# Finer-grained hand-offs at the two ends of the kernel: batch 0's layer-norm statistics in halves, and per-bank release of the down-projection output

A Trainium2 kernel in raw Bass, reviewed for correctness before it was run.

## The reference

~~~python
import numpy as np
import jax
import jax.numpy as jnp
def _softmax(x, axis=-1):
    return jax.nn.softmax(x, axis=axis)
def _gelu(x):
    return jax.nn.gelu(x, approximate=True)
def _silu(x):
    return jax.nn.silu(x)
def _sigmoid(x):
    return jax.nn.sigmoid(x)
def _layernorm(x, axis=-1, eps=1e-05):
    m = jnp.mean(x, axis=axis, keepdims=True)
    v = jnp.var(x, axis=axis, keepdims=True)
    return (x - m) / jnp.sqrt(v + eps)
def _scatter_add(tgt, idx, src, axis=0):
    return tgt.at[idx].add(src)
def _segment_sum(src, seg, n):
    return jax.ops.segment_sum(src, seg, n)
kernel_name = 'mk_seq_preln_d1_jaxref_r4_4589a2'
def setup_inputs(seed: int=0):
    np.random.seed(seed)
    _w = jnp.asarray
    def _L0_attn_setup():
        import jax, jax.numpy as jnp
        import numpy as np
        B, T, D = (1, 512, 512)
        H, DK, DV, M = (16, 64, 128, 64)
        KEY_DIM, VALUE_DIM = (H * DK, H * DV)
        EPS = 1e-05
        CLAMP_MIN, CLAMP_MAX = (-32.0, 32.0)
        XAVIER_GAIN = 2.0 ** (-2.5)
        def _chunk_abc(q, k, v, s):
            scale = q.shape[-1] ** (-0.5)
            z = jax.lax.cumlogsumexp(s, axis=2)
            g = jnp.exp(jnp.concatenate([z[:, :, :1], z[:, :, :-1]], axis=2) - z)
            p = jnp.exp(s - z)
            tfirst = lambda x: jnp.moveaxis(x, 2, 0)
            qT, kT, vT, pT, gT = map(tfirst, (q * scale, k, v, p, g))
            b, h = (q.shape[0], q.shape[1])
            hk0 = jnp.zeros((b, h, q.shape[-1], s.shape[-1]), q.dtype)
            def step_k(hk, x):
                q_t, k_t, p_t, g_t = x
                hk = hk * g_t[:, :, None, :] + k_t[..., None] * p_t[:, :, None, :]
                return (hk, jnp.einsum('bhk,bhkm->bhm', q_t, hk))
            _, okT = jax.lax.scan(step_k, hk0, (qT, kT, pT, gT))
            pvT = jax.nn.softmax(okT, axis=-1)
            hv0 = jnp.zeros((b, h, s.shape[-1], v.shape[-1]), q.dtype)
            def step_v(hv, x):
                pv_t, v_t, p_t, g_t = x
                hv = hv * g_t[..., None] + p_t[..., None] * v_t[:, :, None, :]
                return (hv, jnp.einsum('bhm,bhmv->bhv', pv_t, hv))
            _, ovT = jax.lax.scan(step_v, hv0, (pvT, vT, pT, gT))
            return jnp.moveaxis(ovT, 0, 2)
        key = jax.random.key(seed)
        ks = jax.random.split(key, 8)
        def w(k, fan_in, fan_out):
            std = XAVIER_GAIN * np.sqrt(2.0 / (fan_in + fan_out))
            return jax.random.normal(k, (fan_in, fan_out), jnp.float32) * std
        return {'hidden_states': jax.random.normal(ks[0], (B, T, D), jnp.float32), 'Wq': w(ks[1], D, KEY_DIM), 'Wk': w(ks[2], D, KEY_DIM), 'Wv': w(ks[3], D, VALUE_DIM), 'Wg': w(ks[4], D, VALUE_DIM), 'Ws': w(ks[5], D, H * M), 'Wo': w(ks[6], VALUE_DIM, D), 'g_norm_weight': jnp.ones((DV,), jnp.float32)}
    _L0_attn_in = _L0_attn_setup()
    def _L0_ffn_setup():
        import jax, jax.numpy as jnp
        import numpy as np
        B, S, H, I = (1, 64, 512, 1536)
        def _quantized_matmul(x, w, scale):
            wq = w.astype(jnp.float8_e4m3fn).astype(x.dtype)
            y = jnp.einsum('bsi,io->bso', x, wq)
            return y * scale
        key = jax.random.key(seed)
        ks = jax.random.split(key, 7)
        return {'x': jax.random.normal(ks[0], (B, S, H), dtype=jnp.float32), 'gate_w': jax.random.normal(ks[1], (H, I), dtype=jnp.float32) * 0.02, 'up_w': jax.random.normal(ks[2], (H, I), dtype=jnp.float32) * 0.02, 'down_w': jax.random.normal(ks[3], (I, H), dtype=jnp.float32) * 0.02, 'gate_scale': jax.random.uniform(ks[4], (I,), dtype=jnp.float32, minval=0.5, maxval=1.5), 'up_scale': jax.random.uniform(ks[5], (I,), dtype=jnp.float32, minval=0.5, maxval=1.5), 'down_scale': jax.random.uniform(ks[6], (H,), dtype=jnp.float32, minval=0.5, maxval=1.5)}
    _L0_ffn_in = _L0_ffn_setup()
    _d = {'L0_attn_hidden_states': _L0_attn_in['hidden_states'], 'L0_attn_Wq': _L0_attn_in['Wq'], 'L0_attn_Wk': _L0_attn_in['Wk'], 'L0_attn_Wv': _L0_attn_in['Wv'], 'L0_attn_Wg': _L0_attn_in['Wg'], 'L0_attn_Ws': _L0_attn_in['Ws'], 'L0_attn_Wo': _L0_attn_in['Wo'], 'L0_attn_g_norm_weight': _L0_attn_in['g_norm_weight'], 'L0_ffn_gate_w': _L0_ffn_in['gate_w'], 'L0_ffn_up_w': _L0_ffn_in['up_w'], 'L0_ffn_down_w': _L0_ffn_in['down_w'], 'L0_ffn_gate_scale': _L0_ffn_in['gate_scale'], 'L0_ffn_up_scale': _L0_ffn_in['up_scale'], 'L0_ffn_down_scale': _L0_ffn_in['down_scale']}
    _x0 = _d['L0_attn_hidden_states']
    _d['L0_attn_hidden_states'] = jax.random.normal(jax.random.fold_in(jax.random.key(seed), 1), (4, 512, 512), dtype=_x0.dtype)
    del _x0
    return _d
def reference(L0_attn_hidden_states, L0_attn_Wq, L0_attn_Wk, L0_attn_Wv, L0_attn_Wg, L0_attn_Ws, L0_attn_Wo, L0_attn_g_norm_weight, L0_ffn_gate_w, L0_ffn_up_w, L0_ffn_down_w, L0_ffn_gate_scale, L0_ffn_up_scale, L0_ffn_down_scale):
    def _L0_attn_ref(hidden_states, Wq, Wk, Wv, Wg, Ws, Wo, g_norm_weight):
        import jax, jax.numpy as jnp
        import numpy as np
        B, T, D = (1, 512, 512)
        H, DK, DV, M = (16, 64, 128, 64)
        KEY_DIM, VALUE_DIM = (H * DK, H * DV)
        EPS = 1e-05
        CLAMP_MIN, CLAMP_MAX = (-32.0, 32.0)
        XAVIER_GAIN = 2.0 ** (-2.5)
        def _chunk_abc(q, k, v, s):
            scale = q.shape[-1] ** (-0.5)
            z = jax.lax.cumlogsumexp(s, axis=2)
            g = jnp.exp(jnp.concatenate([z[:, :, :1], z[:, :, :-1]], axis=2) - z)
            p = jnp.exp(s - z)
            tfirst = lambda x: jnp.moveaxis(x, 2, 0)
            qT, kT, vT, pT, gT = map(tfirst, (q * scale, k, v, p, g))
            b, h = (q.shape[0], q.shape[1])
            hk0 = jnp.zeros((b, h, q.shape[-1], s.shape[-1]), q.dtype)
            def step_k(hk, x):
                q_t, k_t, p_t, g_t = x
                hk = hk * g_t[:, :, None, :] + k_t[..., None] * p_t[:, :, None, :]
                return (hk, jnp.einsum('bhk,bhkm->bhm', q_t, hk))
            _, okT = jax.lax.scan(step_k, hk0, (qT, kT, pT, gT))
            pvT = jax.nn.softmax(okT, axis=-1)
            hv0 = jnp.zeros((b, h, s.shape[-1], v.shape[-1]), q.dtype)
            def step_v(hv, x):
                pv_t, v_t, p_t, g_t = x
                hv = hv * g_t[..., None] + p_t[..., None] * v_t[:, :, None, :]
                return (hv, jnp.einsum('bhm,bhmv->bhv', pv_t, hv))
            _, ovT = jax.lax.scan(step_v, hv0, (pvT, vT, pT, gT))
            return jnp.moveaxis(ovT, 0, 2)
        b, t, _ = hidden_states.shape
        to_heads = lambda x, d: jnp.transpose(x.reshape(b, t, H, d), (0, 2, 1, 3))
        q = to_heads(hidden_states @ Wq, DK)
        k = to_heads(hidden_states @ Wk, DK)
        v = to_heads(hidden_states @ Wv, DV)
        s = jnp.clip(to_heads(hidden_states @ Ws, M), CLAMP_MIN, CLAMP_MAX)
        o = jnp.transpose(_chunk_abc(q, k, v, s), (0, 2, 1, 3))
        g = (hidden_states @ Wg).reshape(b, t, H, DV)
        o = o * jax.lax.rsqrt(jnp.mean(jnp.square(o), axis=-1, keepdims=True) + EPS) * g_norm_weight
        o = o * (g * jax.nn.sigmoid(g))
        return o.reshape(b, t, VALUE_DIM) @ Wo
    def _L0_ffn_ref(x, gate_w, up_w, down_w, gate_scale, up_scale, down_scale):
        import jax, jax.numpy as jnp
        import numpy as np
        B, S, H, I = (1, 64, 512, 1536)
        def _quantized_matmul(x, w, scale):
            wq = w.astype(jnp.float8_e4m3fn).astype(x.dtype)
            y = jnp.einsum('bsi,io->bso', x, wq)
            return y * scale
        gate = jax.nn.silu(_quantized_matmul(x, gate_w, gate_scale))
        up = _quantized_matmul(x, up_w, up_scale)
        fuse = gate * up
        return _quantized_matmul(fuse, down_w, down_scale)
    x = L0_attn_hidden_states
    x = x + _L0_attn_ref(_layernorm(x, axis=-1), L0_attn_Wq, L0_attn_Wk, L0_attn_Wv, L0_attn_Wg, L0_attn_Ws, L0_attn_Wo, L0_attn_g_norm_weight)
    x = x + _L0_ffn_ref(_layernorm(x, axis=-1), L0_ffn_gate_w, L0_ffn_up_w, L0_ffn_down_w, L0_ffn_gate_scale, L0_ffn_up_scale, L0_ffn_down_scale)
    return x
_drawn_inputs = setup_inputs
def setup_inputs(seed=0):
    import zlib
    import numpy as np
    out = dict(_drawn_inputs(seed))
    spreads = {'L0_attn_g_norm_weight': (1.0, 0.6)}
    factors = {'L0_attn_Wq': 8.0,
     'L0_attn_Wk': 8.0,
     'L0_attn_Wv': 4.799,
     'L0_attn_Wg': 4.776,
     'L0_attn_Ws': 8.0,
     'L0_attn_Wo': 4.773}
    for name, (base, spread) in spreads.items():
        noise = np.random.default_rng([zlib.crc32(name.encode()), seed]).standard_normal(out[name].shape)
        drawn = base * np.exp(spread * noise) if base else spread * noise
        out[name] = jnp.asarray(drawn.astype(out[name].dtype))
    for name, factor in factors.items():
        out[name] = (out[name] * factor).astype(out[name].dtype)
    return out
~~~

## The kernel before

This version passed the check below.

Parts that the change does not touch are left out, as marked.

~~~python
from contextlib import ExitStack
import concourse.bass as bass
from concourse import mybir
from concourse.alu_op_type import AluOpType as ALU
F32 = mybir.dt.float32
F32R = mybir.dt.float32r
I32 = mybir.dt.int32
ACT = mybir.ActivationFunctionType
AX = mybir.AxisListType
P = 128
B, T, D = 4, 512, 512
H, DK, DV, M = 16, 64, 128, 64
F = 1536
KT = D // P
CH = T // P
PAIRS = H // 2
UNITS = PAIRS * B
TILES = B * CH
FT = F // P
EPS = 1e-5
CLAMP = 32.0
SCALE = DK ** -0.5
FP8_MAX = 448.0
FP8_MIN_NORMAL = 2.0 ** -6
ROUNDER = 1.5 * 2.0 ** 20
HUGE = 3.0e38
Q8_STEPS = 8
QF = D * F // P
QC = 212
QC0 = QF - QC * (UNITS - B)
assert 0 < QC0 <= QC
EARLY = 4
ST, VG0, QT, VG1, KTJ, VG2, VG3 = range(7)
JOBS = 7
def gsa_swiglu(nc, x, Wq, Wk, Wv, Wg, Ws, Wo, gnorm, gate_w, up_w, down_w, gate_s, up_s, down_s, out):
    fp8_scratch = nc.dram_tensor("fp8_weights", (3, P, QF), F32, kind="Internal").ap()
    flat = [w.rearrange("a b -> (a b)").rearrange("(p c) -> p c", p=P) for w in (gate_w, up_w, down_w)]
    top = ExitStack()
    with top:
        def sb(name, shape, dt=F32, ctx=top):
            return ctx.enter_context(nc.sbuf_tensor(name, shape, dt))
        def sem(name):
            return top.enter_context(nc.semaphore(name))
        y = sb("y", [P, TILES, D])
        ident = sb("ident", [P, P])
        bank = [top.enter_context(nc.psum_tensor(f"bank{i}", [P, 512], F32)) for i in range(8)]
        xh, xl = (sb(n, [P, KT, B * T], F32R) for n in ("xT_hi", "xT_lo"))
        vgh, vgl = (sb(n, [P, KT, 2 * 2 * DV], F32R) for n in ("wvg_hi", "wvg_lo"))
        neg_half = sb("neg_half", [P, 2 * CH])
        mx, sm = sb("slot_max", [P, 2 * CH]), sb("slot_sum", [P, 2 * CH])
        last_mv, last_sd = mx[:, :].rearrange("p (t s) -> p t s", s=2), sm[:, 0:CH]
        gs, us = sb("gate_scale", [P, FT]), sb("up_scale", [P, FT])
        s_early = [sem("early_gate_loaded"), sem("early_up_loaded")]
        s_gu = sem("gate_up_done")
        shared = (y, ident, bank, xh, xl, vgh, vgl, neg_half, mx, sm, last_mv, last_sd, gs, us,
                  s_early, s_gu)
        attention(nc, sb, sem, x, Wq, Wk, Wv, Wg, Ws, Wo, gnorm, flat, gate_s, up_s, fp8_scratch, shared)
        feed_forward(nc, sb, sem, fp8_scratch, down_s, out, shared)
def gate_up_columns(scratch, k_tiles, f0, f1):
    return scratch.rearrange("p c -> (p c)").rearrange("(k q n) -> q k n", k=k_tiles, q=P)[:, :, f0 * P:f1 * P]
def gate_up_product(pe, dst, w, at, xh, xl, b):
    for k in range(KT):
        for part in (xh, xl):
            mm = pe.matmul(dst[:, :], w[:, k, at:at + P], part[:, k, bass.ds(b * T, T)],
                           start=(k == 0 and part is xh), stop=(k == KT - 1 and part is xl))
    return mm
def norm_stats(dve, y, b, stats, mv, sd, s_step, s_var, ready=None):
    for c in range(CH):
        if ready:
            dve.wait_ge(*ready[c])
        st = dve.bn_stats(stats[:, c, :], y[:, CH * b + c, :])
    st.then_inc(s_step[0], 1)
    norm_aggregate(dve, stats, mv, sd, s_step, s_var)
def norm_aggregate(dve, stats, mv, sd, s_step, s_var):
    dve.wait_ge(s_step[0], s_step[1] + 1)
    for c in range(CH):
        st = dve.bn_aggr(mv[:, c, :], stats[:, c, :])
    st.then_inc(s_step[0], 1)
    dve.wait_ge(s_step[0], s_step[1] + 2)
    dve.tensor_scalar(sd, mv[:, :, 1], EPS, None, ALU.add).then_inc(s_var, 1)
def attention(nc, sb_top, sem, x, Wq, Wk, Wv, Wg, Ws, Wo, gnorm, flat, gate_s, up_s, fp8_scratch, shared):
    y, ident, bank, xh, xl, vgh, vgl, neg_half, mx, sm, last_mv, last_sd, gs, us, s_early, s_gu = shared
    PJ, A, (T0, T1, T2, T3) = bank[0:2], bank[2:4], bank[4:8]
    with ExitStack() as ctx:
        def sb(name, shape, dt=F32):
            return sb_top(name, shape, dt, ctx)
        wh = {n: sb(f"w{n}_hi", [P, KT, P], F32R) for n in "sqk"}
        wl = {n: sb(f"w{n}_lo", [P, KT, P], F32R) for n in "sqk"}
        woh, wol = (sb(n, [P, 2, D], F32R) for n in ("wo_hi", "wo_lo"))
        stage = sb("stage", [P, D])
        stage_vg = sb("stage_vg", [P, KT, 4 * DV])
        qT, kT = sb("qT", [P, T]), sb("kT", [P, T])
        k_tok, e_tok, c_inv = (sb(n, [P, CH, P]) for n in ("k_tok", "e_tok", "c_inv"))
        eT = [sb(f"eT{i}", [P, T]) for i in range(2)]
        cT = [sb(f"cT{i}", [P, T]) for i in range(2)]
# ... lines 96 to 113 left out
        def norm_tile(t):
            return (eT[0][:, :], cT[0][:, :])[t % 2] if t in (2 * CH + 2, 2 * CH + 3) else xn2[t % 2]
        stats = [q8_flat[:, D + 24 * b:D + 24 * (b + 1)].rearrange("p (t s) -> p t s", s=6) for b in range(B)]
        mv = [q8t_flat[:, D + 8 * b:D + 8 * (b + 1)].rearrange("p (t s) -> p t s", s=2) for b in range(B)]
        sd = [q8t_flat[:, D + 32 + CH * b:D + 32 + CH * (b + 1)] for b in range(B)]
        s_const = sem("const_ready")
        s_x0, s_x = [sem(f"x0_loaded{c}") for c in range(CH)], [None] + [sem(f"x_loaded{b}") for b in range(1, B)]
        s_fp8_out = sem("fp8_stored")
        s_gn, s_sc = sem("gnorm_loaded"), sem("gate_up_scales_loaded")
        s_hgs = sem("half_gate_scale_ready")
        s_last_var = sem("last_var_ready")
        s_mv, s_var = sem("ln_stats_step"), sem("ln_var_ready")
        s_n, s_ntr = sem("n_ready"), sem("n_transposed")
        s_nh, s_nl = sem("nT_hi_ready"), sem("nT_lo_ready")
        s_sd = sem("ln_sd_ready")
        s_neg = sem("exponent_ready")
        s_zero, s_gnh = sem("states_zeroed"), sem("half_gnorm_ready")
# ... lines 131 to 157 left out
        def tokens_after(j):
            b = {VG0: 1, VG1: 2, VG2: 3}.get(j, B)
            return range(CH * b, min(CH * (b + 1), TILES))
        def token_tile(t):
            if t % 4 < 2:
                return o[:, 2 * (t % 4):2 * (t % 4) + 2, :].rearrange("p a d -> p (a d)")
            return aT[:, t % 4 - 2, :, :].rearrange("p c t -> p (c t)")
        def split_next(i, tail):
            return i == 2 and not tail, i in (0, B)
        @block.sync
        def _(sp):
            def load_x(b):
                if b == 0:
                    for c in range(CH):
                        sp.dma_start(y[:, c, :], x[0, P * c:P * (c + 1), :]).then_inc(s_x0[c], 16)
                    return
                sp.dma_start(y[:, CH * b:CH * (b + 1), :],
                             x[b].rearrange("(c p) d -> p c d", p=P)).then_inc(s_x[b], 16)
            load_x(0)
            sp.dma_start(half_gn[:, :], gnorm.rearrange("(p a) -> p a", a=1)).then_inc(s_gn, 16)
# ... lines 178 to 216 left out
            with nc.allow_non_contiguous_dma(reason="per-feature scales, once"):
                for tile, scale in ((gs, gate_s), (us, up_s)):
                    sp.dma_start(tile[:, :], scale.rearrange("(f p) -> p f", p=P)).then_inc(s_sc, 16)
            load_o(0, 0)
            load_q8(0)
# ... lines 222 to 242 left out
        def _(pe):
# ... lines 244 to 310 left out
            def out_product(u, pair_ready, banks=A):
# ... lines 312 to 315 left out
                for c, dst in enumerate((T2, banks[0], banks[1], T0)):
# ... lines 317 to 319 left out
                    product3(dst[:, :], [(oh[:, a, cols], ol[:, a, cols], woh[:, a, :], wol[:, a, :])
                                         for a in range(2)]).then_inc(s_y, 1)
            def unit(u, i, last=False, tail=False):
                par = i % 2
                first = isinstance(u, int) and u == 0
# ... lines 325 to 382 left out
                if tail and i >= 2:
                    pe.wait_ge(s_nl, CH * (i - 2) + (2 if last else CH))
                for c in range(CH - 1):
                    dst = (T1[:, 0:256], T1[:, 256:512], T3[:, 0:256])[c]
# ... lines 387 to 442 left out
            def early_product(f, n):
                pe.wait_ge(s_early[n], 16)
                mm = gate_up_product(pe, bank[2 * f + n], (vgh, vgl)[n], f * P, xh, xl, 0)
                if n:
                    mm.then_inc(s_gu, 1)
            def norm_transposes(b, tiles, banks):
                for c, dst in zip(tiles, banks):
                    t = CH * b + c
# ... lines 451 to 488 left out
        def _(act):
# ... lines 490 to 500 left out
            def split_o(pair, a):
                act.wait_ge(s_stage, (pair * 5 + 4 + a) * 16)
                act.activation(stage[:, :], stage[:, :], ACT.Copy, scale=half_gn[:, 0:1]).then_inc(s_wos, 1)
                act.wait_ge(s_wos, pair * 2 + a + 1)
                copy(woh[:, a, :], stage[:, :]).then_inc(s_wh, 1)
            def evac(j, u, i):
# ... lines 507 to 522 left out
                else:
# ... lines 524 to 527 left out
                    if not (first and c == 0):
                        act.wait_ge(s_g, u * CH + c)
                    act.activation(th[:, :], src[:, 2 * DV:4 * DV], ACT.Tanh, scale=0.5).then_inc(s_th, 1)
            def norm_hi(b, tiles, banks):
                for c, src in zip(tiles, banks):
                    t = CH * b + c
# ... lines 534 to 536 left out
            def out_hi(u, banks=A):
                for a in range(2):
                    act.wait_ge(s_tro, 2 * u + a + 1)
                    copy(oh[:, a, :], banks[a][:, :]).then_inc(s_oh, 1)
            def unit(u, i, last=False, tail=False):
                first = isinstance(u, int) and u == 0
                nu, ni = u + 1, i + 1
# ... lines 544 to 581 left out
                if outputs:
                    if not first:
                        act.wait_ge(s_y, CH * u)
                    split_o(0 if first else h_of[0] + 1, 0)
                if not last:
                    evac(KTJ, nu, ni)
# ... lines 588 to 591 left out
                if outputs:
                    split_o(0 if first else h_of[0] + 1, 1)
                if not first:
                    act.wait_ge(s_tro, 2 * u)
# ... lines 596 to 643 left out
        def _(pool):
            pool.memset(ident[:, :], 1.0).then_inc(s_const, 1)
            pool.wait_ge(s_const, 1)
            pool.affine_select(out=ident[:, :], in_=ident[:, :], compare_op=ALU.is_equal, fill=0.0, base=0,
                               pattern=[[1, P]], channel_multiplier=-1).then_inc(s_const, 1)
            pool.memset(tri[:, :], 1.0).then_inc(s_const, 1)
            pool.memset(neg_half[:, :], -0.5).then_inc(s_neg, 1)
            pool.wait_ge(s_neg, 1)
            pool.wait_ge(s_const, 3)
            pool.affine_select(out=tri[:, :], in_=tri[:, :], compare_op=ALU.is_ge, fill=0.0, base=0,
                               pattern=[[1, P]], channel_multiplier=-1).then_inc(s_const, 1)
            def lo(n, w_lo, w_hi, w):
                pool.wait_ge(s_wh, n)
                pool.tensor_tensor(w_lo, w, w_hi.bitcast(F32), ALU.subtract).then_inc(s_wl, 1)
            def lo_w(n, pair):
                name = "sqk"[n]
                lo(pair * 5 + n + 1, wl[name][:, :, :], wh[name][:, :, :],
                   stage[:, :].rearrange("p (k n) -> p k n", k=KT))
            def lo_vg(pair, k):
                pool.wait_ge(s_vgh, pair * KT + k + 1)
                pool.tensor_tensor(vgl[:, k, :], stage_vg[:, k, :], vgh[:, k, :].bitcast(F32), ALU.subtract
                                   ).then_inc(s_vgl2, 1)
            def unit(u, i, last=False, tail=False):
                projections, outputs = split_next(i, tail)
                first = isinstance(u, int) and u == 0
                if not first:
                    rsqrt(u - 1)
                if i == 3 and not tail:
                    pool.wait_ge(s_job, u * JOBS + VG3 + 1)
                    for k in range(2, KT):
                        lo_vg(h_of[0] + 1, k)
                if projections:
                    for n in range(3):
                        lo_w(n, h_of[0] + 1)
                if outputs:
                    pair = 0 if first else h_of[0] + 1
                    for a in range(2):
                        if not first:
                            pool.wait_ge(s_y, CH * u)
                        lo(pair * 5 + 4 + a, wol[:, a, :], woh[:, a, :], stage[:, :])
            def norm_rsqrt(b, n):
                pool.wait_ge(s_var, n + 1)
                pool.tensor_tensor(sd[b], sd[b], neg_half[:, 0:CH], ALU.pow).then_inc(s_sd, 1)
            def rsqrt(u):
                pool.wait_ge(s_ms, u + 1)
                pool.tensor_tensor(rstd[:, :], ssq[:, :], neg_half[:, :], ALU.pow).then_inc(s_rstd, 1)
            h_of = [0]
            norm_rsqrt(0, 0)
            lo_w(0, 0)
            for k in range(2, KT):
                lo_vg(0, k)
            norm_rsqrt(1, 1)
            lo_w(1, 0)
            norm_rsqrt(2, 2)
            lo_w(2, 0)
            norm_rsqrt(3, 3)
            unit(0, 0)
            with pool.Fori(0, PAIRS - 1) as h:
                h_of[0] = h
                for i in range(1, B + 1):
                    unit(h * B + i, i)
            for i in range(1, B):
                unit((PAIRS - 1) * B + i, i, last=(i == B - 1), tail=True)
                norm_rsqrt(i - 1, B + i - 1)
            rsqrt(UNITS - 1)
            pool.wait_ge(s_last_var, 1)
            pool.tensor_tensor(last_sd, last_sd, neg_half[:, 0:CH], ALU.pow)
        @block.vector
        def _(dve):
            tri4 = tri[:, :].rearrange("p (c t) -> p c t", c=1).broadcast_to([P, CH, P])
            def lo(dst, src, hi):
                return dve.tensor_tensor(dst, src, hi.bitcast(F32), ALU.subtract)
            def lo_vg(pair, k):
                dve.wait_ge(s_vgh, pair * KT + k + 1)
                lo(vgl[:, k, :], stage_vg[:, k, :], vgh[:, k, :]).then_inc(s_vgl, 1)
            def clip(u, i):
                dve.wait_ge(s_job, u * JOBS + ST + 1)
                if not isinstance(u, int) or u >= 2:
                    dve.wait_ge(s_b, u - 1)
                dve.tensor_scalar(eT[i % 2][:, :], PJ[(JOBS * i + ST) % 2][:, :], -CLAMP, CLAMP,
                                  ALU.max, ALU.min).then_inc(s_clip, 1)
            def sums(u, i):
                dve.wait_ge(s_e, u + 1)
                if not isinstance(u, int) or u >= 2:
                    dve.wait_ge(s_trc, u - 1)
                dve.tensor_tensor_scan(cT[i % 2][:, :], eT[i % 2][:, :], eT[i % 2][:, :], 0.0, ALU.add,
                                       ALU.bypass).then_inc(s_scan, 1)
                dve.wait_ge(s_scan, u + 1)
                dve.reciprocal(cT[i % 2][:, :], cT[i % 2][:, :]).then_inc(s_cinv, 1)
            def gate(c, u, i):
# ... lines 734 to 736 left out
                dve.scalar_tensor_tensor(out=g[i % 2][:, c, :], in0=th[:, :], scalar=1.0,
                                         in1=PJ[(JOBS * i + (VG0, VG1, VG2, VG3)[c]) % 2][:, 2 * DV:4 * DV],
                                         op0=ALU.add, op1=ALU.mult).then_inc(s_g, 1)
            def mask(u, s_in, s_out, used, count):
                dve.wait_ge(s_in, u + 1)
                if count is not None:
                    dve.wait_ge(used, count)
                for a in range(2):
                    dve.tensor_tensor(aT[:, a, :, :], A[a][:, :].rearrange("p (c t) -> p c t", c=CH), tri4,
                                      ALU.mult).then_inc(s_out, 1)
            def states(u, dst, width, parts, s_step):
                for c in range(CH - 1):
                    if c:
                        dve.wait_ge(s_step, u * 3 + c)
                    for a in range(2):
                        rows, cols = slice(64 * a, 64 * (a + 1)), slice(width * a, width * (a + 1))
                        src = parts(c)[rows, cols]
                        if c == 0:
                            st = dve.tensor_copy(dst[rows, c, cols], src)
                        else:
                            st = dve.tensor_tensor(dst[rows, c, cols], src, dst[rows, c - 1, cols], ALU.add)
                    st.then_inc(s_step, 1)
            def mean_square(u):
                dve.wait_ge(s_sq, 8 * (u + 1))
                dve.tensor_scalar(ssq[:, :], ssq[:, :], 1.0 / DV, EPS, ALU.mult, ALU.add).then_inc(s_ms, 1)
            def norm_gate(u, i):
                dve.wait_ge(s_rstd, u + 1)
# ... lines 764 to 768 left out
                                                      op0=ALU.mult, op1=ALU.mult)
                st.then_inc(s_og, 1)
            def out_lo(u, banks=A):
                for a in range(2):
                    dve.wait_ge(s_oh, 2 * u + a + 1)
                    lo(ol[:, a, :], banks[a][:, :], oh[:, a, :]).then_inc(s_ol, 1)
            def add_y(u, i, c, banks=A):
                dve.wait_ge(s_y, CH * u + c + 1)
                t = CH * (i % B) + c
                dve.tensor_tensor(y[:, t, :], y[:, t, :], (T2, banks[0], banks[1], T0)[c][:, :], ALU.add
                                  ).then_inc(s_ya, 1)
            def norm_statistics(b):
                dve.wait_ge(s_ya, CH * (UNITS - B + b + 1))
                if b == 0:
                    dve.wait_ge(s_fp8_out, 16 * (UNITS - B + 1))
                norm_stats(dve, y, b, stats[b], mv[b], sd[b], (s_mv, 2 * (B + b)), s_var)
            def norm_tokens(b, tiles):
                dve.wait_ge(s_sd, B + b + 1)
                for c in tiles:
                    t = CH * b + c
                    if t >= 2 and t - 2 * CH not in (2, 3):
                        dve.wait_ge(s_ntr, t - 1)
                    dve.tensor_scalar(norm_tile(t), y[:, t, :], mv[b][:, c, 0:1], sd[b][:, c:c + 1],
                                      ALU.subtract, ALU.mult).then_inc(s_n, 1)
            def norm_lo(b, tiles, banks):
                for c, src in zip(tiles, banks):
                    t = CH * b + c
                    dve.wait_ge(s_nh, t + 1)
                    cols = slice(t * P, (t + 1) * P)
                    lo(xl[:, :, cols], src[:, :].rearrange("p (k t) -> p k t", k=KT), xh[:, :, cols]
                       ).then_inc(s_nl, 1)
            def quantise(u, steps):
                n_q = QC0 if isinstance(u, int) else QC
                w, t = (q[:, :, 0:n_q] for q in (q8, q8t))
                todo = (
                    lambda: dve.tensor_scalar(t.bitcast(I32), w.bitcast(I32), 0x7F800000, None, ALU.bitwise_and),
                    lambda: dve.tensor_scalar(t, t, FP8_MIN_NORMAL, ROUNDER, ALU.max, ALU.mult),
                    lambda: dve.tensor_tensor(w, w, t, ALU.add),
                    lambda: dve.tensor_tensor(w, w, t, ALU.subtract),
                    lambda: dve.tensor_tensor(t, w, w, ALU.mult),
                    lambda: dve.tensor_scalar(t, t, FP8_MAX ** 2, FP8_MAX ** 2, ALU.max, ALU.subtract),
                    lambda: dve.tensor_scalar(t, t, HUGE, HUGE, ALU.mult, ALU.mult),
                    lambda: dve.scalar_tensor_tensor(out=w, in0=t, scalar=0.0, in1=w, op0=ALU.mult, op1=ALU.add))
                for n in range(Q8_STEPS)[steps]:
                    if n == 0:
                        dve.wait_ge(s_q8in, (u + 1) * 48)
                    else:
                        dve.wait_ge(s_q8, u * Q8_STEPS + n)
                    todo[n]().then_inc(s_q8, 1)
            def unit(u, i, last=False, tail=False):
                first = isinstance(u, int) and u == 0
                nu, ni = u + 1, i + 1
                if i == 3 and not tail:
                    dve.wait_ge(s_job, u * JOBS + VG3 + 1)
                    for k in range(2):
                        lo_vg(h_of[0] + 1, k)
                mask(u, s_a, s_am, s_o, None if first else 2 * u)
                if not first and not last:
                    norm_gate(u - 1, i - 1)
# ... lines 828 to 859 left out
                step(dve.tensor_tensor(p3, p3, mx[:, :].rearrange("p (s a) -> p s a", a=1).broadcast_to(
                    [P, 2 * CH, M]), ALU.subtract), wait=False)
                if not first:
                    out_lo(u - 1)
# ... lines 864 to 869 left out
                dve.wait_ge(s_exp, u + 1)
                step(dve.tensor_reduce(sm[:, :], p3, AX.X, ALU.add))
                step(dve.reciprocal(rs[:, :], sm[:, :]))
                step(dve.tensor_tensor(p3, p3, rs[:, :].rearrange("p (s a) -> p s a", a=1).broadcast_to(
                    [P, 2 * CH, M]), ALU.mult), wait=False)
                if not first:
                    for c in range(CH):
# ... lines 877 to 885 left out
                if not tail:
                    quantise(u, slice(0, 5))
                mask(u, s_b, s_bm, s_ok, u + 1)
                if not tail:
                    quantise(u, slice(5, Q8_STEPS))
                if tail:
                    norm_statistics(i - 1)
                if not last:
                    gate(2, nu, ni)
                if tail:
                    norm_tokens(i - 1, range(CH) if last else (0, 1))
                mean_square(u)
                if not last:
                    gate(3, nu, ni)
            def batch_3_stats(c):
                dve.wait_ge(s_ya, CH * (UNITS - 1) + c + 1)
                st = dve.bn_stats(stats[B - 1][:, c, :], y[:, CH * (B - 1) + c, :])
                if c == CH - 1:
                    st.then_inc(s_mv, 1)
            h_of = [0]
            dve.memset(hk[:, :, :], 0.0)
            dve.memset(hv[:, :, :], 0.0).then_inc(s_zero, 1)
            dve.wait_ge(s_zero, 1)
            def x_lo(t):
                dve.wait_ge(s_xh, t + 1)
                lo(xl[:, :, t * P:(t + 1) * P], bank[4 + t % 4][:, :].rearrange("p (k t) -> p k t", k=KT),
                   xh[:, :, t * P:(t + 1) * P]).then_inc(s_xl, 1)
            def token_stats(b):
                norm_stats(dve, y, b, stats[b], mv[b], sd[b], (s_mv, 2 * b), s_var,
                           [(s_x0[c] if b == 0 else s_x[b], 16) for c in range(CH)])
            def token_norm(t):
                b, c = t // CH, t % CH
                dve.wait_ge(s_sd, b + 1)
                if t >= 4:
                    dve.wait_ge(s_xtr, t - 3)
                dve.tensor_scalar(token_tile(t), y[:, t, :], mv[b][:, c, 0:1], sd[b][:, c:c + 1],
                                  ALU.subtract, ALU.mult).then_inc(s_xn, 1)
            token_stats(0)
            for t in range(CH):
                token_norm(t)
            for t in range(CH):
                x_lo(t)
            for k in range(2):
                lo_vg(0, k)
            token_stats(1)
            clip(0, 0)
            for t in range(CH, 2 * CH):
                token_norm(t)
            for b in range(1, B):
                if b + 1 < B:
                    token_stats(b + 1)
                gate(b - 1, 0, 0)
                for t in range(CH * b, CH * (b + 1)):
# ... lines 939 to 949 left out
                    unit(h * B + i, i)
            for i in range(1, B):
                unit((PAIRS - 1) * B + i, i, last=(i == B - 1), tail=True)
            norm_lo(2, (0, 1), (T0, T2))
            norm_lo(2, (2, 3), (T1, T3))
            norm_gate(UNITS - 1, B - 1)
            out_lo(UNITS - 1, (T1, T3))
            for c in range(CH):
                add_y(UNITS - 1, B - 1, c, (T1, T3))
                if c:
                    batch_3_stats(c - 1)
            batch_3_stats(CH - 1)
            dve.wait_ge(s_sc, 32)
            dve.wait_ge(s_hgs, 1)
            dve.tensor_tensor(us[:, :], us[:, :], gs[:, :], ALU.mult)
            norm_aggregate(dve, stats[B - 1], last_mv, last_sd, (s_mv, 2 * (2 * B - 1)), s_last_var)
def feed_forward(nc, sb_top, sem, fp8_scratch, down_s, out, shared):
    y, ident, bank, xh, xl, wg0, wu0, neg_half, _, _, mv, sd, hgs, gus, s_early, s_gu = shared
    Y = bank[4:8]
    NB = B - 1
    with ExitStack() as ctx:
        def sb(name, shape, dt=F32):
            return sb_top(name, shape, dt, ctx)
        wg, wu = (sb(n, [P, KT, F - EARLY * P], F32R) for n in ("w_gate", "w_up"))
        wd = sb("w_down", [P, FT, D], F32R)
        xn = sb("xn", [P, CH, D])
        ds_row = sb("down_scale", [P, D])
        th, ga = (sb(n, [P, 2, T]) for n in ("tanh_half", "gated"))
        fh, fl = (sb(n, [P, 2, T], F32R) for n in ("fuse_hi", "fuse_lo"))
        res = sb("result", [P, CH, D])
        PARTS = FT // EARLY
        s_wgu = [sem(f"gate_up_loaded{n}") for n in range(PARTS)]
        s_wd = [sem(f"down_loaded{n}") for n in range(PARTS)]
        s_ds = sem("down_scale_loaded")
        s_xn, s_xtr, s_xh, s_xl = sem("n3_ready"), sem("n3_transposed"), sem("n3T_hi_ready"), sem("n3T_lo_ready")
        s_th, s_ga, s_fu = sem("tanh2_ready"), sem("gated_ready"), sem("fuse_ready")
        s_fh, s_fl, s_dn = sem("fuse_hi_ready"), sem("fuse_lo_ready"), sem("down_done")
        s_ys, s_res, s_out = sem("y_scaled"), sem("result_ready"), sem("result_stored")
        block = ctx.enter_context(nc.Block())
        def blocks(eng, tokens):
            tokens(0, first=True)
            with eng.Fori(1, B - 1) as b:
                tokens(b)
            tokens(B - 1, last=True)
        @block.sync
        def _(sp):
            down = fp8_scratch[2].rearrange("p c -> (p c)").rearrange("(k q n) -> q k n", k=FT, q=P)
            for n in range(PARTS):
                f0, f1 = n * EARLY, (n + 1) * EARLY
                if n:
                    for m, w in enumerate((wg, wu)):
                        sp.dma_start(w[:, :, (f0 - EARLY) * P:(f1 - EARLY) * P].bitcast(F32),
                                     gate_up_columns(fp8_scratch[m], KT, f0, f1)).then_inc(s_wgu[n], 16)
                sp.dma_start(wd[:, f0:f1, :].bitcast(F32), down[:, f0:f1, :]).then_inc(s_wd[n], 16)
                if n == 0:
                    sp.dma_start(ds_row[:, :], down_s.rearrange("(a n) -> a n", a=1).broadcast_to([P, D])
                                 ).then_inc(s_ds, 16)
            with sp.Fori(0, B) as b:
                for c in range(CH):
# ... lines 1009 to 1013 left out
        def _(pe):
            def gate_up(b, f, first):
                pe.wait_ge(s_fu, b * FT + f - 1)
                if first and f % EARLY == 0:
                    pe.wait_ge(s_wgu[f // EARLY], 32)
                at = (f if f < EARLY else f - EARLY) * P
                for n, w in enumerate((wg0, wu0) if f < EARLY else (wg, wu)):
                    mm = gate_up_product(pe, bank[2 * (f % 2) + n], w, at, xh, xl, b)
                mm.then_inc(s_gu, 1)
            def tokens(b, first=False, last=False):
                for f in range(FT):
                    if first and f == 0:
                        for c in range(CH):
# ... lines 1027 to 1030 left out
                            mm.then_inc(s_xtr, 1)
                    if f + 2 < FT:
                        gate_up(b, f + 2, first)
                    elif not last:
                        gate_up(b + 1, f + 2 - FT, False)
                    if first and f == 0:
                        pe.wait_ge(s_xl, CH)
                    pe.wait_ge(s_fh, b * FT + f + 1)
                    pe.wait_ge(s_fl, b * FT + f + 1)
                    if first and f % EARLY == 0:
                        pe.wait_ge(s_wd[f // EARLY], 16)
                    for c in range(CH):
                        if f == 0 and not first:
                            pe.wait_ge(s_ys, (b - 1) * CH + c + 1)
                        for part in (fh, fl):
                            mm = pe.matmul(Y[c][:, :], part[:, f % 2, c * P:(c + 1) * P], wd[:, f, :],
                                           start=(f == 0 and part is fh), stop=(f == FT - 1 and part is fl))
                    mm.then_inc(s_dn, 1)
            blocks(pe, tokens)
        @block.scalar
        def _(act):
            def feature(b, f, early):
                act.wait_ge(s_gu, b * FT + f + 1)
                if not early:
                    act.wait_ge(s_ga, b * FT + f - 1)
                act.activation(th[:, f % 2, :], bank[2 * (f % 2)][:, :], ACT.Tanh, scale=hgs[:, f:f + 1]
                               ).then_inc(s_th, 1)
                act.wait_ge(s_fu, b * FT + f + 1)
                if not early:
                    act.wait_ge(s_dn, b * FT + f - 1)
                act.activation(fh[:, f % 2, :], ga[:, f % 2, :], ACT.Copy).then_inc(s_fh, 1)
            def tokens(b, first=False, last=False):
                for f in range(FT):
                    feature(b, f, first and f < 2)
                    if first and f == 0:
# ... lines 1066 to 1073 left out
        def _(dve):
            for c in range(CH):
                dve.tensor_scalar(xn[:, c, :], y[:, NB * CH + c, :], mv[:, c, 0:1], sd[:, c:c + 1],
                                  ALU.subtract, ALU.mult).then_inc(s_xn, 1)
            def fuse(b, f, early):
                dve.wait_ge(s_th, b * FT + f + 1)
                if not early:
                    dve.wait_ge(s_fl, b * FT + f - 1)
                    dve.wait_ge(s_fh, b * FT + f - 1)
                dve.scalar_tensor_tensor(out=ga[:, f % 2, :], in0=th[:, f % 2, :], scalar=1.0,
                                         in1=bank[2 * (f % 2)][:, :], op0=ALU.add, op1=ALU.mult
                                         ).then_inc(s_ga, 1)
                dve.wait_ge(s_ga, b * FT + f + 1)
                dve.scalar_tensor_tensor(out=ga[:, f % 2, :], in0=ga[:, f % 2, :], scalar=gus[:, f:f + 1],
                                         in1=bank[2 * (f % 2) + 1][:, :], op0=ALU.mult, op1=ALU.mult
                                         ).then_inc(s_fu, 1)
                dve.wait_ge(s_fh, b * FT + f + 1)
                dve.tensor_tensor(fl[:, f % 2, :], ga[:, f % 2, :], fh[:, f % 2, :].bitcast(F32),
                                  ALU.subtract).then_inc(s_fl, 1)
            def scale(b, first):
                dve.wait_ge(s_dn, b * FT + FT)
                if first:
                    dve.wait_ge(s_ds, 16)
                for c in range(CH):
                    if not first:
                        dve.wait_ge(s_out, b * 16 * CH)
                    dve.tensor_tensor(res[:, c, :], Y[c][:, :], ds_row[:, :], ALU.mult).then_inc(s_ys, 1)
            def residual(b, first):
                for c in range(CH):
                    dve.wait_ge(s_ys, b * CH + c + 1)
                    dve.tensor_tensor(res[:, c, :], res[:, c, :],
                                      y[:, c, :] if first else y[:, bass.ds(b * CH + c, 1), :].rearrange(
                                          "p a d -> p (a d)"), ALU.add).then_inc(s_res, 1)
            def tokens(b, first=False, last=False):
                for f in range(2, FT):
                    fuse(b, f, False)
                if not last:
                    fuse(b + 1, 0, False)
                scale(b, first)
                if not last:
                    fuse(b + 1, 1, False)
                residual(b, first)
            fuse(0, 0, True)
            for c in range(CH):
                dve.wait_ge(s_xh, c + 1)
                cols = slice((NB * CH + c) * P, (NB * CH + c + 1) * P)
                dve.tensor_tensor(xl[:, :, cols], Y[c][:, :].rearrange("p (k t) -> p k t", k=KT),
                                  xh[:, :, cols].bitcast(F32), ALU.subtract).then_inc(s_xl, 1)
            fuse(0, 1, True)
            blocks(dve, tokens)
_INS = ["L0_attn_hidden_states", "L0_attn_Wq", "L0_attn_Wk", "L0_attn_Wv", "L0_attn_Wg", "L0_attn_Ws",
        "L0_attn_Wo", "L0_attn_g_norm_weight", "L0_ffn_gate_w", "L0_ffn_up_w", "L0_ffn_down_w",
        "L0_ffn_gate_scale", "L0_ffn_up_scale", "L0_ffn_down_scale"]
def kernel(**inputs):
    import numpy as _np
    import concourse.bacc as _bacc
    from concourse import mybir as _mybir
    from concourse.bass_utils import run_bass_kernel_spmd as _run
    nc = _bacc.Bacc("TRN2", target_bir_lowering=False, num_devices=1)
    arrays, args = {}, []
    for name in _INS:
        a = _np.ascontiguousarray(inputs[name])
        arrays[f"in_{name}"] = a
        args.append(nc.dram_tensor(f"in_{name}", a.shape, _mybir.dt.from_np(a.dtype), kind="ExternalInput").ap())
    args.append(nc.dram_tensor("out_0", (B, T, D), F32, kind="ExternalOutput").ap())
    gsa_swiglu(nc, *args)
    r = _run(nc, [arrays], core_ids=[0])
    return r.results[0]["out_0"]
~~~

## The change

The change shortens the kernel's start and its end. Batch 0's mean and variance are computed in two halves of two token tiles, so GpSimd can start the first inverse square roots while the later tiles of x are still arriving; every later count on `s_mv`, `s_var` and `s_sd` moves up to match. In the feed-forward part a new semaphore, `s_bank`, announces each of the first three output banks as its last matmul ends, so VectorE need not wait for all four. In the last batch scaling and residual alternate tile by tile, so each result tile can be stored while the next is finished.

~~~diff
--- before.py
+++ after.py
@@ -63,22 +63,23 @@
         for part in (xh, xl):
             mm = pe.matmul(dst[:, :], w[:, k, at:at + P], part[:, k, bass.ds(b * T, T)],
                            start=(k == 0 and part is xh), stop=(k == KT - 1 and part is xl))
     return mm
-def norm_stats(dve, y, b, stats, mv, sd, s_step, s_var, ready=None):
-    for c in range(CH):
+def norm_stats(dve, y, b, stats, mv, sd, s_step, s_var, ready=None, tiles=range(CH)):
+    for c in tiles:
         if ready:
             dve.wait_ge(*ready[c])
         st = dve.bn_stats(stats[:, c, :], y[:, CH * b + c, :])
     st.then_inc(s_step[0], 1)
-    norm_aggregate(dve, stats, mv, sd, s_step, s_var)
-def norm_aggregate(dve, stats, mv, sd, s_step, s_var):
+    norm_aggregate(dve, stats, mv, sd, s_step, s_var, tiles)
+def norm_aggregate(dve, stats, mv, sd, s_step, s_var, tiles=range(CH)):
     dve.wait_ge(s_step[0], s_step[1] + 1)
-    for c in range(CH):
+    for c in tiles:
         st = dve.bn_aggr(mv[:, c, :], stats[:, c, :])
     st.then_inc(s_step[0], 1)
     dve.wait_ge(s_step[0], s_step[1] + 2)
-    dve.tensor_scalar(sd, mv[:, :, 1], EPS, None, ALU.add).then_inc(s_var, 1)
+    cols = slice(tiles[0], tiles[-1] + 1)
+    dve.tensor_scalar(sd[:, cols], mv[:, cols, 1], EPS, None, ALU.add).then_inc(s_var, 1)
 def attention(nc, sb_top, sem, x, Wq, Wk, Wv, Wg, Ws, Wo, gnorm, flat, gate_s, up_s, fp8_scratch, shared):
     y, ident, bank, xh, xl, vgh, vgl, neg_half, mx, sm, last_mv, last_sd, gs, us, s_early, s_gu = shared
     PJ, A, (T0, T1, T2, T3) = bank[0:2], bank[2:4], bank[4:8]
     with ExitStack() as ctx:
@@ -680,32 +681,33 @@
                     for a in range(2):
                         if not first:
                             pool.wait_ge(s_y, CH * u)
                         lo(pair * 5 + 4 + a, wol[:, a, :], woh[:, a, :], stage[:, :])
-            def norm_rsqrt(b, n):
+            def norm_rsqrt(b, n, cols=slice(0, CH)):
                 pool.wait_ge(s_var, n + 1)
-                pool.tensor_tensor(sd[b], sd[b], neg_half[:, 0:CH], ALU.pow).then_inc(s_sd, 1)
+                pool.tensor_tensor(sd[b][:, cols], sd[b][:, cols], neg_half[:, cols], ALU.pow).then_inc(s_sd, 1)
             def rsqrt(u):
                 pool.wait_ge(s_ms, u + 1)
                 pool.tensor_tensor(rstd[:, :], ssq[:, :], neg_half[:, :], ALU.pow).then_inc(s_rstd, 1)
             h_of = [0]
-            norm_rsqrt(0, 0)
+            norm_rsqrt(0, 0, slice(0, 2))
+            norm_rsqrt(0, 1, slice(2, CH))
             lo_w(0, 0)
             for k in range(2, KT):
                 lo_vg(0, k)
-            norm_rsqrt(1, 1)
+            norm_rsqrt(1, 2)
             lo_w(1, 0)
-            norm_rsqrt(2, 2)
+            norm_rsqrt(2, 3)
             lo_w(2, 0)
-            norm_rsqrt(3, 3)
+            norm_rsqrt(3, 4)
             unit(0, 0)
             with pool.Fori(0, PAIRS - 1) as h:
                 h_of[0] = h
                 for i in range(1, B + 1):
                     unit(h * B + i, i)
             for i in range(1, B):
                 unit((PAIRS - 1) * B + i, i, last=(i == B - 1), tail=True)
-                norm_rsqrt(i - 1, B + i - 1)
+                norm_rsqrt(i - 1, B + i)
             rsqrt(UNITS - 1)
             pool.wait_ge(s_last_var, 1)
             pool.tensor_tensor(last_sd, last_sd, neg_half[:, 0:CH], ALU.pow)
         @block.vector
@@ -780,11 +782,11 @@
             def norm_statistics(b):
                 dve.wait_ge(s_ya, CH * (UNITS - B + b + 1))
                 if b == 0:
                     dve.wait_ge(s_fp8_out, 16 * (UNITS - B + 1))
-                norm_stats(dve, y, b, stats[b], mv[b], sd[b], (s_mv, 2 * (B + b)), s_var)
+                norm_stats(dve, y, b, stats[b], mv[b], sd[b], (s_mv, 2 * (B + b + 1)), s_var)
             def norm_tokens(b, tiles):
-                dve.wait_ge(s_sd, B + b + 1)
+                dve.wait_ge(s_sd, B + b + 2)
                 for c in tiles:
                     t = CH * b + c
                     if t >= 2 and t - 2 * CH not in (2, 3):
                         dve.wait_ge(s_ntr, t - 1)
@@ -910,18 +912,19 @@
                 dve.wait_ge(s_xh, t + 1)
                 lo(xl[:, :, t * P:(t + 1) * P], bank[4 + t % 4][:, :].rearrange("p (k t) -> p k t", k=KT),
                    xh[:, :, t * P:(t + 1) * P]).then_inc(s_xl, 1)
             def token_stats(b):
-                norm_stats(dve, y, b, stats[b], mv[b], sd[b], (s_mv, 2 * b), s_var,
-                           [(s_x0[c] if b == 0 else s_x[b], 16) for c in range(CH)])
+                norm_stats(dve, y, b, stats[b], mv[b], sd[b], (s_mv, 2 * (b + 1)), s_var, CH * [(s_x[b], 16)])
             def token_norm(t):
                 b, c = t // CH, t % CH
-                dve.wait_ge(s_sd, b + 1)
+                dve.wait_ge(s_sd, b + 2 if t >= 2 else 1)
                 if t >= 4:
                     dve.wait_ge(s_xtr, t - 3)
                 dve.tensor_scalar(token_tile(t), y[:, t, :], mv[b][:, c, 0:1], sd[b][:, c:c + 1],
                                   ALU.subtract, ALU.mult).then_inc(s_xn, 1)
-            token_stats(0)
+            for n in range(2):
+                norm_stats(dve, y, 0, stats[0], mv[0], sd[0], (s_mv, 2 * n), s_var, [(s, 16) for s in s_x0],
+                           range(2 * n, 2 * n + 2))
             for t in range(CH):
                 token_norm(t)
             for t in range(CH):
                 x_lo(t)
@@ -961,9 +964,9 @@
             batch_3_stats(CH - 1)
             dve.wait_ge(s_sc, 32)
             dve.wait_ge(s_hgs, 1)
             dve.tensor_tensor(us[:, :], us[:, :], gs[:, :], ALU.mult)
-            norm_aggregate(dve, stats[B - 1], last_mv, last_sd, (s_mv, 2 * (2 * B - 1)), s_last_var)
+            norm_aggregate(dve, stats[B - 1], last_mv, last_sd, (s_mv, 4 * B), s_last_var)
 def feed_forward(nc, sb_top, sem, fp8_scratch, down_s, out, shared):
     y, ident, bank, xh, xl, wg0, wu0, neg_half, _, _, mv, sd, hgs, gus, s_early, s_gu = shared
     Y = bank[4:8]
     NB = B - 1
@@ -983,8 +986,9 @@
         s_ds = sem("down_scale_loaded")
         s_xn, s_xtr, s_xh, s_xl = sem("n3_ready"), sem("n3_transposed"), sem("n3T_hi_ready"), sem("n3T_lo_ready")
         s_th, s_ga, s_fu = sem("tanh2_ready"), sem("gated_ready"), sem("fuse_ready")
         s_fh, s_fl, s_dn = sem("fuse_hi_ready"), sem("fuse_lo_ready"), sem("down_done")
+        s_bank = sem("output_bank_done")
         s_ys, s_res, s_out = sem("y_scaled"), sem("result_ready"), sem("result_stored")
         block = ctx.enter_context(nc.Block())
         def blocks(eng, tokens):
             tokens(0, first=True)
@@ -1044,8 +1048,10 @@
                             pe.wait_ge(s_ys, (b - 1) * CH + c + 1)
                         for part in (fh, fl):
                             mm = pe.matmul(Y[c][:, :], part[:, f % 2, c * P:(c + 1) * P], wd[:, f, :],
                                            start=(f == 0 and part is fh), stop=(f == FT - 1 and part is fl))
+                        if c + 1 < CH and f == FT - 1:
+                            mm.then_inc(s_bank, 1)
                     mm.then_inc(s_dn, 1)
             blocks(pe, tokens)
         @block.scalar
         def _(act):
@@ -1089,30 +1095,36 @@
                                          ).then_inc(s_fu, 1)
                 dve.wait_ge(s_fh, b * FT + f + 1)
                 dve.tensor_tensor(fl[:, f % 2, :], ga[:, f % 2, :], fh[:, f % 2, :].bitcast(F32),
                                   ALU.subtract).then_inc(s_fl, 1)
-            def scale(b, first):
-                dve.wait_ge(s_dn, b * FT + FT)
-                if first:
-                    dve.wait_ge(s_ds, 16)
-                for c in range(CH):
+            def scale(b, first, tiles=range(CH)):
+                for c in tiles:
+                    if c + 1 < CH:
+                        dve.wait_ge(s_bank, b * (CH - 1) + c + 1)
+                    else:
+                        dve.wait_ge(s_dn, b * FT + FT)
+                    if first:
+                        dve.wait_ge(s_ds, 16)
                     if not first:
                         dve.wait_ge(s_out, b * 16 * CH)
                     dve.tensor_tensor(res[:, c, :], Y[c][:, :], ds_row[:, :], ALU.mult).then_inc(s_ys, 1)
-            def residual(b, first):
-                for c in range(CH):
+            def residual(b, first, tiles=range(CH)):
+                for c in tiles:
                     dve.wait_ge(s_ys, b * CH + c + 1)
                     dve.tensor_tensor(res[:, c, :], res[:, c, :],
                                       y[:, c, :] if first else y[:, bass.ds(b * CH + c, 1), :].rearrange(
                                           "p a d -> p (a d)"), ALU.add).then_inc(s_res, 1)
             def tokens(b, first=False, last=False):
                 for f in range(2, FT):
                     fuse(b, f, False)
-                if not last:
-                    fuse(b + 1, 0, False)
+                if last:
+                    for c in range(CH):
+                        scale(b, first, (c,))
+                        residual(b, first, (c,))
+                    return
+                fuse(b + 1, 0, False)
                 scale(b, first)
-                if not last:
-                    fuse(b + 1, 1, False)
+                fuse(b + 1, 1, False)
                 residual(b, first)
             fuse(0, 0, True)
             for c in range(CH):
                 dve.wait_ge(s_xh, c + 1)
~~~

## The check

The check is the build for the chip, then a run in the instruction-level simulator with its race detector on. The run must end, and the outputs must be finite and agree with the reference within bounds. The ways it can end:

A. it passes
B. a data race: two accesses to the same memory (SBUF, PSUM or DRAM) that nothing orders, a PSUM bank conflict among them
C. a semaphore race: a wait that different increments can meet, or an increment or clear that is not ordered with a wait and can change what the wait sees
D. deadlock or hang: instructions wait on each other for ever, whether the build finds the cycle, the simulator stops, or the run times out
E. NaN or inf turns up in an output or on the way
F. wrong values: finite, but they differ from the reference by more than the check allows
G. a read of memory that was never written or still holds another tile's data, or an access out of bounds
H. the build refuses the kernel: no space, an operand or instruction that the hardware rules do not allow, or a check of the builder such as low-precision accumulation
I. the chip stops the program with an error

## The review, before the run

The riskiest part is the renumbering of three shared semaphores, so those counts come first.

**`s_mv` (VectorE only).** Each `norm_stats` adds 2.
- The halves of batch 0 use bases 0 and 2. Batches 1 to 3 use `2 * (b + 1)` = 4, 6, 8, which leaves 10.
- The tail uses `2 * (B + b + 1)` = 10, 12, 14, which leaves 16.
- `batch_3_stats` adds 1, and the final `norm_aggregate` has base `4 * B` = 16. It waits for 17, then 18. All agree.

**`s_var` (VectorE to GpSimd).**
- The prologue increments it five times. GpSimd waits for 1, 2, 3, 4, 5 through n = 0 to 4.
- In the tail `norm_rsqrt(i - 1, B + i)` waits for 6, 7, 8, which are the sixth to eighth increments. The last batch still uses `s_last_var`.

**`s_sd` (GpSimd to VectorE).**
- Values 1 and 2 are the halves; batch b is b + 2.
- `b + 2 if t >= 2 else 1` gives 1 for tiles 0 and 1, 2 for tiles 2 and 3, then 3, 4, 5.
- The tail waits for `B + b + 2` = 6, 7, 8. Correct.
- Each of the three semaphores has one incrementing engine, so no wait has two possible sources.

**Memory of the halves.** GpSimd raises `sd[0][:, 0:2]` to its power while VectorE may write `sd[0][:, 2:4]`, `mv` and `stats` of tiles 2 and 3. These are disjoint columns. `mv[:, cols, 1]`, `sd[:, cols]` and `neg_half[:, cols]` all have shape [P, 2]. `s_x[0]` is None, but `token_stats` now runs only for b ≥ 1, and the halves index `s_x0[c]`.

**Aliasing.** `stats` lies in the buffer that `load_q8(0)` fills; its guard is not among the lines shown. A guard counted on `s_mv`, `s_var` or `s_sd` would now fire one batch early. The shown `s_xn` increments keep their counts, so a guard on those would be unaffected. This remains a residual risk.

**`s_bank`.** PE increments it for c = 0, 1, 2 at `f == FT - 1`, on the matmul with stop set: three per batch. VectorE waits for `b * (CH - 1) + c + 1`, and tile 3 keeps `s_dn` at `b * FT + FT`. No matmul carries both increments. Matmuls complete in order, so the last one covers its accumulation chain.

**PSUM banks.** VectorE may read `Y[0]` while PE writes `Y[1]` to `Y[3]`. The Trainium skill's PSUM page says collisions are per bank and quadrant, and these are different banks. PE's next write to `Y[c]` still waits on `s_ys`, whose order and count are unchanged.

**Deadlock.** `fuse(b + 1, 0)` still precedes `scale`, so PE can issue `gate_up(b + 1, 2)`. The last batch has no next fuse, and PE skips its next `gate_up` there. No new cycle appears.

**`res` and `s_out`, the place that deserves the least trust.** In the last batch, `scale` for c = 1 waits for `s_out` at 3·64 = 192 while the store of batch 3 tile 0 may already be adding to it. The DMA page of the Trainium skill warns that a later DMA can fill the count for an earlier one. Here it cannot. VectorE already saw 192 at c = 0, and that store is issued only after c = 0's residual raised `s_res`. All twelve earlier stores have therefore landed, and the repeated wait is redundant. A very strict detector might still object.

**Last-batch order.** `residual` waits for `s_ys` at `b * CH + c + 1`, which the preceding `scale` supplies. `s_res` still rises in order of c, and each store reads a different slice from the next scale's write.

**Numerics.** Every element gets the same operations on the same operands. One semaphore is added and no SBUF.

Chances: A 0.87, B 0.04, C 0.04, D 0.02, E 0.005, F 0.01, G 0.005, H 0.01, I 0.
Forecast: A.

## The result

The version passed the check.

## Which parts matter

Each of these was run through the same check:

- the change without its part at lines 80 to 691 (from `dve.tensor_scalar(sd, mv[:, :, 1], EPS, None, ALU.add).then_inc(s_var,`) of the kernel before: read memory that it had not written, or went out of bounds ("RuntimeError: Attempt to read data for sbuf tensor q8t (id: 50) accessed memory that's partially uninitialized")
- the change without its part at lines 695 to 786 (from `norm_rsqrt(1, 1)`) of the kernel before: failed with a data race ("RaceCondition: Single-core race (core 0) / WRITE(q8t) without proper synchronization with prior op WRITE(q8t) which is Pool instruction #16, but this WRITE is only synchronized with Pool instructions through #12. / Prior Instruction I-3076 :  PL TensorTensor wait:S[ln_var_ready]>=2 out=[dt.float32@q8t_set+548:[[636, 128], [1, 4]]] in=[dt.float32@q8t_set+548:[[636, 128], [1, 4]], dt.float32@neg_half_set:[[8, 128], [1, 4]]] op=AluOpType.pow  update:S[ln_sd_ready]++1")
- the change without its part at lines 1093 to 1114 (from `def scale(b, first):`) of the kernel before: passed the check

## Why

**Column ranges of the halves.** Batch 0's statistics now reach `norm_aggregate` two tiles at a time. The first call has aggregated only tiles 0 and 1 when it forms the variance plus epsilon. `cols = slice(tiles[0], tiles[-1] + 1)` limits that step to `sd[:, 0:2]` and `mv[:, 0:2, 1]`.

The run without the part at lines 80 to 691 shows the cost of full width. That part also holds the new `norm_rsqrt` and its two calls for batch 0. The run stopped with: "Attempt to read data for sbuf tensor q8t (id: 50) accessed memory that's partially uninitialized". `mv` and `sd` are views of `q8t_flat`. The full-width `mv[:, :, 1]` of the first call would read tiles 2 and 3 before any `bn_aggr` wrote them. The message names the tensor, not the instruction, so that link is read from the code.

**Renumbered semaphores.** Splitting batch 0 adds one increment to `s_var` and one to `s_sd`, and two to `s_mv`. GpSimd must therefore wait one higher for every later batch: `norm_rsqrt(1, 2)` waits for `s_var` at 3, and so on to 5, then 6, 7, 8 in the tail.

The run without lines 695 to 786 kept `norm_rsqrt(1, 1)`, which waits for 2, a value the second half of batch 0 already supplies. The race report names this instruction. It waits on `ln_var_ready` for 2 and works on four columns at element 548 of `q8t`. `sd[b]` starts at `D + 32 + CH * b`, so 548 = 512 + 32 + 4 is `sd[1]`. The power could run before VectorE had produced batch 1's variance.

The spacing fits too. After the second half's power come one `lo_w(0, 0)`, two `lo_vg(0, k)` and the power on `sd[1]`, four instructions later, as #16 is after #12. The write of `sd[1]` in `token_stats(1)` follows `token_norm(2)` and `token_norm(3)`, which wait for `s_sd` at 2. The later instruction is not printed, so this match is an inference. Why a race was reported and not an unwritten read is not shown.

**Reuse of `q8t`.** `quantise` writes `q8t`, in which `mv` and `sd` lie. `token_norm` waits for `s_sd` at 5 for the tiles of batch 3, so all five prologue powers have ended once VectorE passes that wait. The `token_norm` calls for that batch and the first `unit` call, which holds the first `quantise`, lie in lines left out, so their order is not printed; the pass agrees with `quantise` coming later.

**Bases of `s_mv`.** The prologue ends at 10 and the tail at 16, and the last aggregate uses `4 * B`. The old base `2 * (B + b)` would let `bn_aggr` pass its wait on counts that already stand. That slip alone was not run; the second leave-out contained it but stopped on the `sd[1]` race.

**Output banks.** PE raises `s_bank` three times a batch, on the matmul with stop set for tiles 0 to 2. VectorE waits for `b * (CH - 1) + c + 1`, and tile 3 keeps `s_dn`. The next write to `Y[c]` still waits on `s_ys`. In the last batch the repeated wait for 192 on `s_out` adds nothing, since tile 0 passed it before any store of that batch was released.

The run without lines 1093 to 1114 passed, with `s_bank` raised and never awaited. The waits and the new tile order are thus an option for speed, not needed for correct results.

**Not settled.** No run shows a time. The guard on `load_q8(0)` against the `stats` views lies in lines left out; only the pass speaks for it.

## On a chip

The PSUM page of the Trainium skill says that accesses to different banks do not collide, and that an increment attached to a matmul fires when it completes. This supports reading `Y[0]` while PE writes the other banks. No chip run is shown, so behaviour on hardware and any gain in time stay open.

## The review in hindsight

The forecast was right. The step that decided it was counting `s_mv`, `s_var` and `s_sd` through prologue and tail with real numbers, and checking the column slices of the halves. The two leave-out runs that failed broke in these two places.

There are two weak points. Near its end the review calls `res` and `s_out` "the place that deserves the least trust", although its own argument had closed that wait. The failing runs lay in the statistics hand-off, which it had rightly taken first.

The aliasing paragraph speaks only of `stats` and `load_q8(0)`. It passes over `mv` and `sd`, which the code places in `q8t_flat`, and over `quantise`, which writes `q8t`. For `mv` and `sd` the printed lines go part of the way: `token_norm` waits for `s_sd` at 5 for the tiles of batch 3, on the engine that runs `quantise`. The calls that would show their order lie in lines left out.

## What to carry to other kernels

When one producer step is split in two, narrow every operand to the part that has been produced; the run that kept the full-width read stopped on unwritten memory here. Then raise every later wait on the counters it increments, on all engines, and in the tail as well as the prologue. A wait left one too low need not hang: it can pass on the extra increment and become a data race, as the wait at 2 did here. A part whose removal still passes the check is not thereby shown to be useful; its effect on time needs a measurement.
